# A change to a kernel

A Trainium2 kernel in Tile for eight cores. Each change is traced through the code before it is run; then its result is given, and at the end why.

## The inputs

From the reference program:

~~~python
kernel_name = 'mk_audio_tower_d1_tok_audfeat512_r4_936d05'
~~~

The reference program's inputs, by name, type and shape, before any split over the cores:

~~~text
x: bfloat16 [64, 32, 250]
L0_tok_W_ve: bfloat16 [128, 32]
L0_tok_b_ve: bfloat16 [128]
L0_tok_W_lin: bfloat16 [128, 128]
L0_tok_b_lin: bfloat16 [128]
L0_attn_w_qkv: bfloat16 [384, 128]
L0_attn_w_out: bfloat16 [128, 128]
L0_attn_b_out: bfloat16 [128]
L0_ffn_attn_w: bfloat16 [128, 1]
L0_ffn_attn_b: bfloat16 [1]
L0_ffn_gate_w: bfloat16 [128, 8]
L0_ffn_gate_b: bfloat16 [8]
L0_ffn_w1: bfloat16 [8, 128, 512]
L0_ffn_b1: bfloat16 [8, 512]
L0_ffn_w2: bfloat16 [8, 512, 128]
L0_ffn_b2: bfloat16 [8, 128]
~~~

## The kernel

This version passes the check below.

~~~python
import math
from contextlib import ExitStack
import numpy as np
import ml_dtypes
import concourse.bass as bass
import concourse.tile as tile
from concourse import mybir
from concourse.libnrt import (
    PhysicalAddress,
    get_dma_mask_from_physical,
    logical_to_physical_core_id,
)
F32 = mybir.dt.float32
BF = mybir.dt.bfloat16
U32 = mybir.dt.uint32
ACTF = mybir.ActivationFunctionType
ALU = mybir.AluOpType
AX = mybir.AxisListType
T = 250
HT = 125
D = 128
NB = 8
NH = 8
NE = 8
ALPHA = 0.1
DECAY = -math.log(0.9)
EPS = 1e-5
LIMIT = 64.0
def input_shard_spec():
    return {"x": (("core_a", "core_b", "hbm"), None, None)}
def _smoothing():
    a = np.zeros((T, T))
    a[0, 0] = 1.0
    for t in range(1, T):
        a[t] = (1 - ALPHA) * a[t - 1]
        a[t, t] += ALPHA
    m = 0.5 * (a + a[::-1, ::-1])
    d = np.zeros((T, T))
    for t in range(1, T):
        d[t, t] = 1.0
        d[t, t - 1] = -1.0
    return m @ d
def _consts():
    p = np.arange(128)
    eye = np.eye(128)
    cen = eye - 1.0 / 128
    mdt = _smoothing().T
    md = np.zeros((128, 2, T))
    md[:HT] = mdt.reshape(2, HT, T).transpose(1, 0, 2)
    diag = np.zeros((128, HT))
    k = np.arange(HT)
    diag[:HT] = np.exp(DECAY * np.maximum(k[:, None] - k[None, :], 0))
    q = np.arange(T)
    fq = np.zeros((128, T))
    fk = np.zeros((128, T))
    for j in range(4):
        r = 32 * j + 16
        fq[r] = 1.0
        fk[r] = np.where(q < HT, -q, 0)
        fq[r + 1] = (q >= HT)
        fk[r + 1] = np.where(q >= HT, -q, 0)
        fq[r + 2] = np.where(q < HT, -q, 0)
        fk[r + 2] = (q >= HT)
        fk[r + 3] = 1.0
    row0 = np.zeros((128, T))
    row0[0] = 1.0
    oc = np.full((128, 2), 1.0 / 128)
    dadd = np.zeros((128, HT))
    dadd[:HT] = np.maximum(k[:, None] - k[None, :], 0)
    bm = (p[:, None] // 32 == p[None, :] // 32).astype(float)
    a = np.concatenate([eye, cen, md.reshape(128, 2 * T)], axis=1)
    b = np.concatenate([diag, p[:, None], fq, fk, row0, oc, dadd, np.zeros((128, 1)), bm], axis=1)
    return a.astype(ml_dtypes.bfloat16), b.astype(ml_dtypes.bfloat16)
def kernel(tc, ins, outs):
    nc = tc.nc
    PE, DVE, ACT, POOL, SP = nc.tensor, nc.vector, nc.scalar, nc.gpsimd, nc.sync
    out = outs[0]
    ca_np, cb_np = _consts()
    ca_d = nc.inline_tensor(ca_np, name="const_a")
    cb_d = nc.inline_tensor(cb_np, name="const_b")
    with ExitStack() as st:
        cp = st.enter_context(tc.sbuf_pool(name="consts", bufs=1))
        wk = st.enter_context(tc.sbuf_pool(name="work", bufs=2))
        ps_sc = st.enter_context(tc.psum_pool(name="ps_sc", bufs=2))
        ps_o = st.enter_context(tc.psum_pool(name="ps_o", bufs=1))
        ps_m = st.enter_context(tc.psum_pool(name="ps_m", bufs=3))
        psum_of = (ps_m, "m")
        def mt(shape, dt, name):
            return psum_of[0].tile(shape, dt, name=name, tag=psum_of[1])
        nc.scalar.preload_act_table_set("exp_and_others")
        x_sb = cp.tile([128, 2, T], BF, name="x_sb")
        SP.dma_start(out=x_sb[:], in_=ins["x"][:, :, :].rearrange("(g b) c t -> (b c) g t", g=2))
        ca = cp.tile([128, 256 + 2 * T], BF, name="ca")
        ACT.dma_start(out=ca[:], in_=ca_d[:, :])
        ident = ca[:, 0:128]
        cen = ca[:, 128:256]
        mdt = ca[:, 256:].rearrange("p (c t) -> p c t", c=2)
        wlin = cp.tile([128, 128], BF, name="wlin")
        ACT.dma_start(out=wlin[:], in_=ins["L0_tok_W_lin"][:, :])
        wve = cp.tile([128, 32], BF, name="wve")
        ACT.dma_start(out=wve[:], in_=ins["L0_tok_W_ve"][:, :])
        wqkv = cp.tile([128, 3, 128], BF, name="wqkv")
        SP.dma_start(out=wqkv[:], in_=ins["L0_attn_w_qkv"][:, :].rearrange("(i o) h -> o i h", i=3))
        cb = cp.tile([128, 126 + 3 * T + 2 + HT + 1 + 128], BF, name="cb")
        SP.dma_start(out=cb[:], in_=cb_d[:, :])
        ediag = cb[0:HT, 0:HT]
        fq = cb[:, 126:126 + T]
        fk = cb[:, 126 + T:126 + 2 * T]
        row0 = cb[:, 126 + 2 * T:126 + 3 * T]
        dadd = cb[0:HT, 126 + 3 * T + 2:126 + 3 * T + 2 + HT]
        bmask = cb[:, 126 + 3 * T + 3 + HT:]
        onec = cb[:, 126 + 3 * T:126 + 3 * T + 1]
        bcol = cp.tile([128, 3], BF, name="bcol")
        for i, nm in enumerate(["L0_tok_b_ve", "L0_tok_b_lin", "L0_attn_b_out"]):
            SP.dma_start(out=bcol[:, i:i + 1], in_=ins[nm][:].rearrange("(p o) -> p o", o=1))
        wout = cp.tile([128, 128], BF, name="wout")
        SP.dma_start(out=wout[:], in_=ins["L0_attn_w_out"][:, :])
        aw = cp.tile([128, 1], BF, name="aw")
        SP.dma_start(out=aw[:], in_=ins["L0_ffn_attn_w"][:, :])
        gw_b = cp.tile([128, NE], BF, name="gw_b")
        SP.dma_start(out=gw_b[:], in_=ins["L0_ffn_gate_w"][:, :])
        gb_b = cp.tile([128, NE], BF, name="gb_b")
        SP.dma_start(
            out=gb_b[:],
            in_=ins["L0_ffn_gate_b"][:].rearrange("(o e) -> o e", o=1).to_broadcast([128, NE]),
        )
        w2p = cp.tile([128, 4, 256], BF, name="w2p")
        POOL.memset(w2p[:], 0.0)
        wq_p = cp.tile([128, 8, 32], BF, name="wq_p")
        POOL.memset(wq_p[:], 0.0)
        wk_p = cp.tile([128, 8, 32], BF, name="wk_p")
        POOL.memset(wk_p[:], 0.0)
        brow = cp.tile([128, 128], BF, name="brow")
        POOL.memset(brow[:], 0.0)
        NQ = 3
        qpads, vaugs = [], []
        for i in range(NQ):
            qp = cp.tile([128, 2, 4, T], BF, name=f"qpad{i}")
            (POOL if i == 0 else DVE).memset(qp[:], 0.0)
            qpads.append(qp)
            va = cp.tile([HT, 2, NH, 17], BF, name=f"vaug{i}")
            POOL.memset(va[:, :, :, 16:17], 1.0)
            vaugs.append(va)
        mhalf = cp.tile([HT, 4], F32, name="mhalf")
        POOL.memset(mhalf[:], -0.5)
        b1p = cp.tile([128, 512], BF, name="b1p")
        DVE.memset(b1p[:], 0.0)
        b2p = cp.tile([128, 128], BF, name="b2p")
        DVE.memset(b2p[:], 0.0)
        SP.dma_start(out=b1p[0:NE, :], in_=ins["L0_ffn_b1"][:, :])
        SP.dma_start(out=b2p[0:NE, :], in_=ins["L0_ffn_b2"][:, :])
        NH_BUF = 3
        hbufs = []
        for i in range(NH_BUF):
            hb = cp.tile([128, 4, 256], BF, name=f"hbuf{i}")
            POOL.memset(hb[:, :, T:256], 0.0)
            hbufs.append(hb)
        fqb = cp.tile([128, NB, 2, T], BF, name="fqb")
        POOL.tensor_copy(fqb[:].rearrange("p b g t -> p (b g) t"), fq.unsqueeze(1).to_broadcast([128, 2 * NB, T]))
        w1s = [cp.tile([128, 512], BF, name=f"w1s{i}") for i in range(2 * NB)]
        w2s = [cp.tile([128, 4, 128], BF, name=f"w2s{i}") for i in range(2 * NB)]
        xT_ps = mt([HT, 2, 2, 128], BF, "xT_ps")
        for g in range(2):
            for c in range(2):
                PE.transpose(xT_ps[:, c, g, :], x_sb[:, g, c * HT:(c + 1) * HT], ident)
        xT = cp.tile([HT, 2, 2, 128], BF, name="xT")
        ACT.copy(xT[:], xT_ps[:])
        for i, dst in enumerate([wq_p, wk_p]):
            t_ps = mt([128, 128], F32, "wt_ps")
            PE.matmul(t_ps[:], lhsT=wqkv[:, i, :], rhs=ident, start=True, stop=True)
            DVE.tensor_copy(dst[:, :, 0:16], t_ps[:].rearrange("p (h d) -> p h d", h=8))
        wl_ps = mt([128, 256], F32, "wl_ps")
        PE.matmul(wl_ps[:], lhsT=wlin[:], rhs=ca[:, 0:256], start=True, stop=True)
        wl = cp.tile([128, 256], BF, name="wl")
        DVE.tensor_copy(wl[:], wl_ps[:])
        wve4 = cp.tile([128, 4, 32], BF, name="wve4")
        DVE.tensor_copy(wve4[:], wve[:].unsqueeze(1).to_broadcast([128, 4, 32]))
        xs_ps = mt([128, 2, T], F32, "xs_ps")
        for g in range(2):
            for c in range(2):
                PE.matmul(
                    xs_ps[:, g, :], lhsT=xT[:, c, g, :], rhs=mdt[0:HT, c, :],
                    start=(g == 0 and c == 0), stop=(c == 1), skip_group_check=True,
                )
        xs = cp.tile([128, 2, T], BF, name="xs")
        ACT.copy(xs[:], xs_ps[:])
        w2_ps = mt([128, 256], F32, "w2_ps")
        PE.matmul(w2_ps[:], lhsT=wve4[:].rearrange("p a b -> p (a b)"), rhs=wl[:], start=True, stop=True)
        for s in range(4):
            if s < 2:
                DVE.tensor_copy(w2p[32 * s:32 * s + 32, s, :], w2_ps[32 * s:32 * s + 32, :])
            else:
                ACT.copy(w2p[32 * s:32 * s + 32, s, :], w2_ps[32 * s:32 * s + 32, :])
        def prep_bias():
            bt_ps = mt([128, 4], F32, "bt_ps")
            PE.matmul(bt_ps[:, 0:1], lhsT=wl[:, 0:128], rhs=bcol[:, 0:1], start=True, stop=False, skip_group_check=True)
            PE.matmul(bt_ps[:, 0:1], lhsT=ident, rhs=bcol[:, 1:2], start=False, stop=True, skip_group_check=True)
            PE.matmul(bt_ps[:, 1:2], lhsT=wl[:, 0:128], rhs=bcol[:, 0:1], start=False, stop=False, skip_group_check=True)
            PE.matmul(bt_ps[:, 1:2], lhsT=ident, rhs=bcol[:, 1:2], start=False, stop=False, skip_group_check=True)
            PE.matmul(bt_ps[:, 1:2], lhsT=ident, rhs=bcol[:, 2:3], start=False, stop=True, skip_group_check=True)
            DVE.tensor_copy(btok[:], bt_ps[:, 0:2])
            bc_ps = mt([128, 2], F32, "bc_ps")
            PE.matmul(bc_ps[:], lhsT=cen, rhs=btok[:], start=True, stop=True)
            DVE.tensor_copy(bc[:], bc_ps[:])
        btok = cp.tile([128, 2], BF, name="btok")
        bc = cp.tile([128, 2], F32, name="bc")
        def prep_v():
            t_ps = mt([128, 128], F32, "wt_ps")
            PE.matmul(t_ps[:], lhsT=wqkv[:, 2, :], rhs=ident, start=True, stop=True)
            DVE.tensor_copy(wv[:], t_ps[:])
        def prep_rest():
            wo_ps = mt([128, 256], F32, "wo_ps")
            PE.matmul(wo_ps[:], lhsT=wout[:], rhs=ca[:, 0:256], start=True, stop=True)
            DVE.tensor_copy(wo[:], wo_ps[:])
            br_ps = mt([1, 128], F32, "br_ps")
            PE.matmul(br_ps[:], lhsT=btok[:, 1:2], rhs=ident, start=True, stop=True)
            DVE.tensor_copy(brow[0:1, :], br_ps[:])
            DVE.tensor_copy(awb[:], aw[:].to_broadcast([128, 128]))
            DVE.tensor_copy(gaw[:, 0:NE], gw_b[:])
            DVE.tensor_copy(gaw[:, NE:NE + 1], aw[:])
            DVE.tensor_copy(gb[:], gb_b[:])
            DVE.tensor_copy(iota[:], cb[:, 125:126])
        wv = cp.tile([128, 128], BF, name="wv")
        wo = cp.tile([128, 256], BF, name="wo")
        awb = cp.tile([128, 128], BF, name="awb")
        gaw = cp.tile([128, NE + 1], BF, name="gaw")
        gb = cp.tile([128, NE], F32, name="gb")
        iota = cp.tile([128, 1], F32, name="iota")
        def layernorm(src_ps, bias_col, dst, sq_eng, own=''):
            hc = wk.tile([128, 2, T], BF, name="hc", tag="hc" + own, bufs=3)
            ACT.activation(hc[:], src_ps[:, :, :], ACTF.Identity, bias=bias_col)
            yield 1
            sq = wk.tile([128, 2, T], BF, name="sq", tag="sq" + own)
            sq_eng.tensor_tensor(out=sq[:], in0=hc[:], in1=hc[:], op=ALU.mult)
            yield 1
            var_ps = mt([HT, 4], F32, "var_ps")
            for i in range(2):
                for c in range(2):
                    PE.matmul(
                        var_ps[:, 2 * i + c:2 * i + c + 1], lhsT=sq[:, i, c * HT:(c + 1) * HT],
                        rhs=onec, start=(i == 0 and c == 0), stop=True, skip_group_check=True,
                    )
            yield 1
            var = wk.tile([HT, 4], F32, name="var", tag="var" + own)
            DVE.tensor_scalar(out=var[:], in0=var_ps[:], scalar1=EPS, scalar2=None, op0=ALU.add)
            rs = wk.tile([HT, 4], BF, name="rs", tag="rs" + own)
            POOL.tensor_tensor(out=rs[:], in0=var[:], in1=mhalf[:], op=ALU.pow)
            yield 2
            rb_ps = mt([128, 2, T], F32, "rb_ps")
            for i in range(2):
                for c in range(2):
                    PE.matmul(
                        rb_ps[:, i, c * HT:(c + 1) * HT],
                        lhsT=rs[:, 2 * i + c:2 * i + c + 1].to_broadcast([HT, 128]),
                        rhs=ident[0:HT, 0:HT], start=(i == 0 and c == 0), stop=True, skip_group_check=True,
                    )
            yield 1
            DVE.tensor_tensor(out=dst[:], in0=hc[:], in1=rb_ps[:, :, :], op=ALU.mult)
        flag = cp.tile([1, 1], U32, name="flag")
        def guard_check():
            gm = []
            for w_p in (wq_p, wk_p):
                g_ps = mt([128, 2, 128], F32, "gm_ps")
                for g in range(2):
                    w = w_p[:, 4 * g:4 * g + 4, :].rearrange("p a b -> p (a b)")
                    PE.matmul(g_ps[:, g, :], lhsT=w, rhs=w, start=(g == 0), stop=True, skip_group_check=True)
                g_sb = wk.tile([128, 2, 128], BF, name="gm", tag="gm")
                DVE.tensor_tensor(out=g_sb[:], in0=g_ps[:], in1=bmask.unsqueeze(1).to_broadcast([128, 2, 128]), op=ALU.mult)
                gm.append(g_sb)
            yield 1
            bs = []
            for x, y in ((0, 1), (1, 0)):
                b_ps = mt([128, 2, 128], F32, "gb_ps")
                for g in range(2):
                    PE.matmul(b_ps[:, g, :], lhsT=gm[x][:, g, :], rhs=gm[y][:, g, :],
                              start=(g == 0), stop=True, skip_group_check=True)
                b_sb = wk.tile([128, 2, 128], BF, name="gB", tag="gB")
                ACT.copy(b_sb[:], b_ps[:])
                bs.append(b_sb)
            yield 1
            b2_ps = []
            for x, y in ((1, 0), (0, 1)):
                b_ps = mt([128, 2, 128], F32, "gb2_ps")
                for g in range(2):
                    PE.matmul(b_ps[:, g, :], lhsT=bs[x][:, g, :], rhs=bs[y][:, g, :],
                              start=(g == 0), stop=True, skip_group_check=True)
                b2_ps.append(b_ps)
            b2 = wk.tile([128, 2, 128], F32, name="gB2", tag="gB2", bufs=1)
            ACT.copy(b2[:], b2_ps[0][:])
            yield 1
            rows = wk.tile([128, 2], F32, name="rows", tag="rows", bufs=1)
            prod = wk.tile([128, 2, 128], F32, name="prod", tag="prod", bufs=1)
            for g in range(2):
                DVE.scalar_tensor_tensor(out=prod[:, g, :], in0=b2[:, g, :], scalar=1.0, in1=b2_ps[1][:, g, :],
                                         op0=ALU.mult, op1=ALU.mult, accum_out=rows[:, g:g + 1])
            hm = wk.tile([128, 4], F32, name="hm", tag="hm", bufs=1)
            DVE.tensor_copy(hm[:], bmask[:, 0::32])
            yield 1
            tr_ps = mt([1, 2, 4], F32, "tr_ps")
            for g in range(2):
                PE.matmul(tr_ps[:, g, :], lhsT=rows[:, g:g + 1], rhs=hm[:], start=(g == 0), stop=True, skip_group_check=True)
            yield 1
            ok = wk.tile([1, 8], F32, name="ok", tag="ok", bufs=1)
            DVE.tensor_scalar(out=ok[:], in0=tr_ps[:].rearrange("p g h -> p (g h)"), scalar1=(4.0 * LIMIT / D) ** 8,
                              scalar2=None, op0=ALU.is_le)
            okm = wk.tile([1, 1], F32, name="okm", tag="okm", bufs=1)
            DVE.tensor_reduce(out=okm[:], in_=ok[:], axis=AX.X, op=ALU.min)
            DVE.tensor_scalar(out=flag[:], in0=okm[:], scalar1=-1.0, scalar2=1.0, op0=ALU.mult, op1=ALU.add)
        def true_row_max():
            nonlocal psum_of
            psum_of = (ps_sc, "sc")
            mm = cp.tile([HT, 2, 2, 4, 32], BF, name="mm")
            DVE.memset(mm[:], 0.0)
            with tc.For_i(0, 4, 1) as i:
                h_ps = mt([128, 2, T], F32, "h_ps")
                for a in range(2):
                    PE.matmul(h_ps[:, a, :], lhsT=w2p[:, bass.ds(i, 1), 128:256].rearrange("p s o -> p (s o)"),
                              rhs=xs[:, a, :], start=(a == 0), stop=True, skip_group_check=True)
                nx = wk.tile([128, 2, T], BF, name="nx", tag="nx", bufs=1)
                for _ in layernorm(h_ps, bc[:, 0:1], nx, DVE, 'x'):
                    pass
                for a in range(2):
                    q_ps = mt([128, 2, T], F32, "q_ps")
                    k_ps = mt([128, 2, T], F32, "k_ps")
                    for g in range(2):
                        PE.matmul(q_ps[:, g, :], lhsT=wq_p[:, 4 * g:4 * g + 4, :].rearrange("p a b -> p (a b)"),
                                  rhs=nx[:, a, :], start=(g == 0), stop=True, skip_group_check=True)
                        PE.matmul(k_ps[:, g, :], lhsT=wk_p[:, 4 * g:4 * g + 4, :].rearrange("p a b -> p (a b)"),
                                  rhs=nx[:, a, :], start=(g == 0), stop=True, skip_group_check=True)
                    qx = wk.tile([128, 2, T], BF, name="qx", tag="qx", bufs=1)
                    DVE.scalar_tensor_tensor(
                        out=qx[:], in0=q_ps[:], scalar=1.0 / (4.0 * DECAY),
                        in1=fq.unsqueeze(1).to_broadcast([128, 2, T]), op0=ALU.mult, op1=ALU.add,
                    )
                    kx = wk.tile([128, 2, T], BF, name="kx", tag="kx", bufs=1)
                    DVE.tensor_tensor(out=kx[:], in0=k_ps[:], in1=fk.unsqueeze(1).to_broadcast([128, 2, T]), op=ALU.add)
                    qp = qpads[0]
                    for j in range(4):
                        DVE.tensor_copy(qp[32 * j:32 * j + 32, :, j, :], qx[32 * j:32 * j + 32, :, :])
                    for g in range(2):
                        for j in range(4):
                            for c in range(2):
                                e_ps = mt([HT, T], F32, "e_ps")
                                PE.matmul(e_ps[:], lhsT=qp[:, g, j, c * HT:(c + 1) * HT], rhs=kx[:, g, :],
                                          start=True, stop=False, skip_group_check=True)
                                PE.matmul(e_ps[:, c * HT:(c + 1) * HT], lhsT=dadd, rhs=ident[0:HT, 0:HT],
                                          start=False, stop=True, skip_group_check=True)
                                DVE.tensor_reduce(out=mm[:, c, g, j, 19:20], in_=e_ps[:], axis=AX.X, op=ALU.max, negate=True)
                    f_ps = mt([128, 2, T], F32, "f_ps")
                    for g in range(2):
                        for c in range(2):
                            PE.matmul(f_ps[:, g, c * HT:(c + 1) * HT], lhsT=mm[:, c, g].rearrange("p a b -> p (a b)"),
                                      rhs=ident[0:HT, 0:HT], start=(g == 0 and c == 0), stop=True, skip_group_check=True)
                    DVE.tensor_tensor(
                        out=fqb[:, bass.ds(i + 4 * a, 1), :, :].rearrange("p b g t -> p (b g) t"), in0=f_ps[:],
                        in1=fq.unsqueeze(1).to_broadcast([128, 2, T]), op=ALU.add,
                    )
            psum_of = (ps_m, "m")
        n1 = [cp.tile([128, 2, T], BF, name=f"n1_{p}") for p in range(NB // 2)]
        n2 = [cp.tile([128, 2, T], BF, name=f"n2_{p}") for p in range(NB // 2)]
        attnT = [cp.tile([128, T], BF, name=f"attnT{b}") for b in range(NB)]
        oh = cp.tile([128, NB, 2], BF, name="oh")
        b1c = cp.tile([128, 4, NB], F32, name="b1c")
        gts = cp.tile([128, NB, 2], F32, name="gts")
        idx = cp.tile([128, NB, 8], U32, name="idx")
        def stage_ln1(p):
            h_ps = mt([128, 2, T], F32, "h_ps")
            for i in range(2):
                b = 2 * p + i
                PE.matmul(
                    h_ps[:, i, :], lhsT=w2p[:, b % 4, 128:256], rhs=xs[:, b // 4, :],
                    start=(i == 0), stop=True, skip_group_check=True,
                )
            yield 1
            yield from layernorm(h_ps, bc[:, 0:1], n1[p], DVE)
        qkv = {}
        def stage_qkv(b):
            nT = n1[b // 2][:, b % 2, :]
            q_ps = mt([128, 2, T], F32, "q_ps")
            for g in range(2):
                PE.matmul(
                    q_ps[:, g, :], lhsT=wq_p[:, 4 * g:4 * g + 4, :].rearrange("p a b -> p (a b)"), rhs=nT,
                    start=(g == 0), stop=True, skip_group_check=True,
                )
            yield 1
            q_sb = wk.tile([128, 2, T], BF, name="q_sb", tag="q_sb")
            DVE.scalar_tensor_tensor(
                out=q_sb[:], in0=q_ps[:], scalar=1.0 / (4.0 * DECAY),
                in1=fqb[:, b, :, :], op0=ALU.mult, op1=ALU.add,
            )
            qp = qpads[b % NQ]
            for j in range(4):
                if b == 0 and j % 2:
                    ACT.copy(qp[32 * j:32 * j + 32, :, j, :], q_sb[32 * j:32 * j + 32, :, :])
                else:
                    POOL.tensor_copy(qp[32 * j:32 * j + 32, :, j, :], q_sb[32 * j:32 * j + 32, :, :])
            k_ps = mt([128, 2, T], F32, "k_ps")
            for g in range(2):
                PE.matmul(
                    k_ps[:, g, :], lhsT=wk_p[:, 4 * g:4 * g + 4, :].rearrange("p a b -> p (a b)"), rhs=nT,
                    start=(g == 0), stop=True, skip_group_check=True,
                )
            yield 1
            k_sb = wk.tile([128, 2, T], BF, name="k_sb", tag="k_sb", bufs=3)
            DVE.tensor_tensor(
                out=k_sb[:], in0=k_ps[:], in1=fk.unsqueeze(1).to_broadcast([128, 2, T]), op=ALU.add
            )
            va = vaugs[b % NQ]
            qkv[b] = (qp, k_sb, va)
            v_ps = mt([HT, 2, 128], F32, "v_ps")
            for c in range(2):
                PE.matmul(
                    v_ps[:, c, :], lhsT=nT[:, c * HT:(c + 1) * HT], rhs=wv[:],
                    start=(c == 0), stop=True, skip_group_check=True,
                )
            yield 1
            DVE.tensor_copy(va[:, :, :, 0:16], v_ps[:].rearrange("p c (h d) -> p c h d", h=8))
        tiles = {}
        outs_ps = {}
        def score(t):
            b, c, g = t // 4, t // 2 % 2, t % 2
            qp, k_sb, _ = qkv[b]
            sc = ps_sc.tile([128, 2, 512], F32, name="sc", tag="sc")
            for jj in range(2):
                PE.matmul(
                    sc[0:HT, jj, 0:500], lhsT=k_sb[:, g, c * HT:(c + 1) * HT],
                    rhs=qp[:, g, 2 * jj:2 * jj + 2, :].rearrange("p a t -> p (a t)"),
                    start=True, stop=not diag_on_pe(t), skip_group_check=True,
                )
            if diag_on_pe(t):
                for jj in range(2):
                    PE.matmul(
                        sc[0:HT, jj, 0:500].rearrange("p (a t) -> p a t", a=2)[:, :, c * HT:(c + 1) * HT],
                        lhsT=ident[0:HT, 0:HT], rhs=dadd.unsqueeze(1).to_broadcast([HT, 2, HT]),
                        start=False, stop=True, skip_group_check=True,
                    )
            tiles[t] = sc
        def diag_on_pe(t):
            return t // 2 % 2 == 1
        def expo(t):
            sc = tiles[t]
            pt = wk.tile([HT, 4, T], BF, name="pt", tag="pt", bufs=5)
            ACT.activation(
                pt[:].rearrange("p (a j) t -> p a (j t)", a=2), sc[0:HT, :, 0:500], ACTF.Exp, scale=DECAY
            )
            tiles[t] = pt
        def diag(t):
            if diag_on_pe(t):
                return
            c = t // 2 % 2
            pt = tiles[t]
            DVE.tensor_tensor(
                out=pt[:, :, c * HT:(c + 1) * HT], in0=pt[:, :, c * HT:(c + 1) * HT],
                in1=ediag.unsqueeze(1).to_broadcast([HT, 4, HT]), op=ALU.mult,
            )
        def pv(t):
            b, c, g = t // 4, t // 2 % 2, t % 2
            va = qkv[b][2]
            if t % 4 == 0:
                outs_ps[b] = ps_o.tile([128, 2, NH, 17], F32, name="po", tag="po")
            po, pt = outs_ps[b], tiles.pop(t)
            for j in range(4):
                h = 4 * g + j
                for qc in range(2):
                    PE.matmul(
                        po[:, qc, h, :], lhsT=pt[:, j, 122 * qc:122 * qc + 128], rhs=va[:, c, h, :],
                        start=(c == 0 and g == 0 and j == 0 and qc == 0), stop=(c == 1),
                        skip_group_check=True,
                    )
        def attn_out(b):
            po = outs_ps.pop(b)
            rec = wk.tile([128, 2, NH], F32, name="rec", tag="rec")
            DVE.reciprocal(rec[:], po[:, :, :, 16])
            a_sb = wk.tile([128, 2, NH, 16], BF, name="a_sb", tag="a_sb")
            DVE.tensor_tensor(
                out=a_sb[:], in0=po[:, :, :, 0:16], in1=rec[:].unsqueeze(3).to_broadcast([128, 2, NH, 16]),
                op=ALU.mult,
            )
            yield 1
            at_ps = mt([128, 2, 128], BF, "at_ps")
            for qc in range(2):
                PE.transpose(at_ps[:, qc, :], a_sb[:, qc].rearrange("p h d -> p (h d)"), ident)
            yield 1
            DVE.tensor_copy(attnT[b][:, 0:HT], at_ps[:, 0, 0:HT])
            DVE.tensor_copy(attnT[b][:, HT:T], at_ps[:, 1, 3:128])
        def stage_post(p):
            r_ps = mt([128, 2, T], F32, "r_ps")
            for i in range(2):
                b = 2 * p + i
                PE.matmul(r_ps[:, i, :], lhsT=w2p[:, b % 4, 128:256], rhs=xs[:, b // 4, :],
                          start=(i == 0), stop=False, skip_group_check=True)
                PE.matmul(r_ps[:, i, :], lhsT=wo[:, 128:256], rhs=attnT[b][:],
                          start=False, stop=True, skip_group_check=True)
            yield 1
            yield from layernorm(r_ps, bc[:, 1:2], n2[p], DVE)
            yield 1
            s_ps = mt([128, 2, T], F32, "s_ps")
            PE.matmul(s_ps[:].rearrange("p a t -> p (a t)"), lhsT=awb[:],
                      rhs=n2[p][:].rearrange("p a t -> p (a t)"), start=True, stop=True)
            gs_ps = mt([HT, 2, 2, 9], F32, "gs_ps")
            for i in range(2):
                for c in range(2):
                    PE.matmul(gs_ps[:, i, c, :], lhsT=n2[p][:, i, c * HT:(c + 1) * HT], rhs=gaw[:],
                              start=(i == 0 and c == 0), stop=True, skip_group_check=True)
            yield 1
            mx_s = wk.tile([128, 2], F32, name="mx_s", tag="mx_s")
            DVE.tensor_reduce(out=mx_s[:], in_=s_ps[:], axis=AX.X, op=ALU.max)
            g_sb = wk.tile([HT, 2, 2, 9], F32, name="g_sb", tag="g_sb")
            DVE.tensor_copy(g_sb[:], gs_ps[:])
            sd = wk.tile([HT, 2, 2], F32, name="sd", tag="sd")
            DVE.tensor_tensor(out=sd[:], in0=g_sb[:, :, :, 8], in1=mx_s[0:HT, :].unsqueeze(2).to_broadcast([HT, 2, 2]),
                              op=ALU.subtract)
            DVE.memset(g_sb[:, :, :, 8], 1.0)
            yield 1
            th = half_tanh(sd[:].rearrange("p i c -> p (i c)"), HT, 4)
            yield 1
            e = wk.tile([HT, 4], F32, name="e", tag="e")
            exp_of_tanh(e[:], th, HT, 4)
            yield 1
            lg_ps = mt([128, 2, 9], F32, "lg_ps")
            for i in range(2):
                for c in range(2):
                    PE.matmul(lg_ps[:, i, :], lhsT=e[:, 2 * i + c:2 * i + c + 1].to_broadcast([HT, 128]),
                              rhs=g_sb[:, i, c, :], start=(i == 0 and c == 0), stop=(c == 1), skip_group_check=True)
            yield 1
            n, b0 = 2, 2 * p
            rse = wk.tile([128, 2, 1], F32, name="rse", tag="rse")
            DVE.reciprocal(rse[:], lg_ps[:, :, 8:9])
            lg = wk.tile([128, n, NE], F32, name="lg", tag="lg")
            for i in range(2):
                DVE.scalar_tensor_tensor(out=lg[:, i, :], in0=lg_ps[:, i, 0:8], scalar=rse[:, i, :], in1=gb[:],
                                         op0=ALU.mult, op1=ALU.add)
            mx = wk.tile([128, n, 8], F32, name="mx", tag=f"mx{n}")
            bs = [b0, b0 + 1]
            for i, b in enumerate(bs):
                DVE.max(mx[:, i, :], lg[:, i, :])
            for i, b in enumerate(bs):
                DVE.max_index(idx[:, b, :], mx[:, i, :], lg[:, i, :])
                for k in range(2):
                    ex_id = SP.value_load(idx[0:1, b, k:k + 1], min_val=0, max_val=NE - 1)
                    SP.dma_start(
                        out=w1s[2 * b + k][:],
                        in_=ins["L0_ffn_w1"][bass.ds(ex_id, 1), :, :].rearrange("e d h -> d (e h)"),
                    )
                    SP.dma_start(
                        out=w2s[2 * b + k][:],
                        in_=ins["L0_ffn_w2"][bass.ds(ex_id, 1), :, :].rearrange("e (p c) o -> p (e c) o", c=4),
                    )
            df = wk.tile([128, n * 8], F32, name="df", tag=f"df{n}")
            DVE.tensor_tensor(out=df[:].rearrange("p (a e) -> p a e", a=n), in0=mx[:],
                              in1=mx[:, :, 0:1].to_broadcast([128, n, 8]), op=ALU.subtract)
            idf = wk.tile([128, n, 2], F32, name="idf", tag=f"idf{n}")
            DVE.tensor_copy(idf[:], idx[:, b0:b0 + n, 0:2])
            DVE.tensor_scalar(out=oh[:, b0:b0 + n, :], in0=idf[:], scalar1=iota[:], scalar2=None, op0=ALU.is_equal)
            yield 1
            th = half_tanh(df[:], 128, n * 8)
            bs_ps = mt([128, 4, n], F32, "bs_ps")
            for c in range(4):
                PE.matmul(bs_ps[:, c, :], lhsT=b1p[:, c::4], rhs=oh[:, b0:b0 + n, 1],
                          start=(c == 0), stop=True, skip_group_check=True)
            yield 1
            DVE.tensor_copy(b1c[:, :, b0:b0 + n], bs_ps[:])
            ex = wk.tile([128, n, 8], F32, name="ex", tag=f"ex{n}")
            exp_of_tanh(ex[:].rearrange("p a e -> p (a e)"), th, 128, n * 8)
            z = wk.tile([128, n], F32, name="z", tag=f"z{n}")
            DVE.tensor_reduce(out=z[:], in_=ex[:], axis=AX.X, op=ALU.add)
            z2 = wk.tile([128, n], F32, name="z2", tag=f"z2{n}")
            DVE.tensor_tensor(out=z2[:], in0=ex[:, :, 0], in1=ex[:, :, 1], op=ALU.add)
            z3 = wk.tile([128, n], F32, name="z3", tag=f"z3{n}")
            DVE.scalar_tensor_tensor(out=z3[:], in0=z[:], scalar=1e-9, in1=z2[:], op0=ALU.mult, op1=ALU.add)
            rz = wk.tile([128, n], F32, name="rz", tag=f"rz{n}")
            DVE.reciprocal(rz[:], z3[:])
            DVE.tensor_tensor(out=gts[:, b0:b0 + n, :], in0=ex[:, :, 0:2],
                              in1=rz[:].unsqueeze(2).to_broadcast([128, n, 2]), op=ALU.mult)
        def half_tanh(src, m, n):
            th = wk.tile([m, n], F32, name="th", tag=f"th{n}")
            ACT.activation(th[:], src, ACTF.Tanh, scale=0.5)
            return th
        def exp_of_tanh(dst, th, m, n):
            den = wk.tile([m, n], F32, name="den", tag=f"den{n}")
            DVE.tensor_scalar(out=den[:], in0=th[:], scalar1=-1.0, scalar2=1.0, op0=ALU.mult, op1=ALU.add)
            rden = wk.tile([m, n], F32, name="rden", tag=f"rden{n}")
            DVE.reciprocal(rden[:], den[:])
            DVE.scalar_tensor_tensor(out=dst, in0=th[:], scalar=1.0, in1=rden[:], op0=ALU.add, op1=ALU.mult)
        def ffn_hidden(b, k):
            nT = n2[b // 2][:, b % 2, :]
            w1k = w1s[2 * b + k]
            h_ps = ps_sc.tile([128, 2, 512], F32, name="h_ps", tag="sc")
            for c in range(4):
                o = h_ps[:, c // 2, (c % 2) * T:(c % 2) * T + T]
                PE.matmul(o, lhsT=w1k[:, c::4], rhs=nT, start=(c % 2 == 0), stop=(k == 1), skip_group_check=True)
                if k == 0:
                    PE.matmul(o, lhsT=b1p[:, c::4], rhs=oh[:, b, 0:1].to_broadcast([128, T]),
                              start=False, stop=True, skip_group_check=True)
            return h_ps
        def ffn_gelu(b, k, h_ps):
            h_sb = hbufs[(2 * b + k) % NH_BUF]
            if k == 0:
                ACT.activation(
                    h_sb[:, :, 0:T].rearrange("p (a j) t -> p a j t", a=2),
                    h_ps[:, :, 0:500].rearrange("p a (j t) -> p a j t", j=2), ACTF.Gelu,
                )
            else:
                for c in range(4):
                    ACT.activation(h_sb[:, c, 0:T], h_ps[:, c // 2, (c % 2) * T:(c % 2) * T + T], ACTF.Gelu,
                                   bias=b1c[:, c, b:b + 1])
            return h_sb
        def ffn_out(b, k, h_sb, y_ps):
            for j in range(2):
                for c in range(4):
                    PE.matmul(
                        y_ps[:, k, j, :], lhsT=h_sb[:, c, j::2], rhs=w2s[2 * b + k][:, c, :],
                        start=(k == 0 and c == 0 and j == 0), stop=False, skip_group_check=True,
                    )
                PE.matmul(y_ps[:, k, j, :], lhsT=oh[:, b, k:k + 1].to_broadcast([128, 128]), rhs=b2p[:],
                          start=False, stop=True, skip_group_check=True)
        def ffn_residual(b):
            r_ps = mt([HT, 2, 128], F32, "r1_ps")
            for j in range(2):
                PE.matmul(r_ps[:, j, :], lhsT=xs[:, b // 4, j::2], rhs=w2p[:, b % 4, 0:128],
                          start=(j == 0), stop=False, skip_group_check=True)
                PE.matmul(r_ps[:, j, :], lhsT=attnT[b][:, j::2], rhs=wo[:, 0:128],
                          start=False, stop=False, skip_group_check=True)
                PE.matmul(r_ps[:, j, :], lhsT=row0[:, 0:HT], rhs=brow[:],
                          start=False, stop=True, skip_group_check=True)
            return r_ps
        def ffn_gelu_out(y_ps):
            eo = wk.tile([HT, 2, 256], BF, name="eo", tag="eo")
            ACT.activation(eo[:], y_ps[0:HT].rearrange("p k j o -> p k (j o)"), ACTF.Gelu)
            return eo
        def ffn_combine(b, eo, r_ps):
            acc = wk.tile([HT, 256], F32, name="acc", tag="acc")
            DVE.scalar_tensor_tensor(
                out=acc[:], in0=eo[:, 0, :], scalar=gts[0:HT, b, 0:1], in1=r_ps[:].rearrange("p j o -> p (j o)"),
                op0=ALU.mult, op1=ALU.add,
            )
            r = round_of(b)
            DVE.scalar_tensor_tensor(
                out=o_sb[r][:, b - R0[r], :], in0=eo[:, 1, :], scalar=gts[0:HT, b, 1:2], in1=acc[:],
                op0=ALU.mult, op1=ALU.add,
            )
        RN = [4, 2, 1, 1]
        R0 = [sum(RN[:r]) for r in range(len(RN))]
        o_sb = [cp.tile([HT, n, 256], BF, name=f"o_sb{r}") for r, n in enumerate(RN)]
        gath = [cp.tile([HT, 8, n, 256], BF, name=f"gath{r}") for r, n in enumerate(RN)]
        out_v = out[:, :, :].rearrange("(r b) (p j) o -> p r b (j o)", r=8, j=2)
        def round_of(b):
            return max(r for r in range(len(RN)) if R0[r] <= b)
        with tc.collective(
            replica_groups=[list(range(8))], shared_outs=[g[:] for g in gath], sems=len(RN)
        ) as cc:
            E = mybir.EngineType
            with tc.manual_schedule(engines={E.Activation, E.PE, E.DVE, E.Pool, E.SP}):
                side = []
                def start(gen, delay=0):
                    side.append([delay, gen])
                def tick():
                    for task in list(side):
                        task[0] -= 1
                        if task[0] <= 0:
                            try:
                                task[0] = next(task[1])
                            except StopIteration:
                                side.remove(task)
                def drain(gen):
                    for _ in gen:
                        pass
                ln0, ln1, gc = stage_ln1(0), stage_ln1(1), guard_check()
                next(gc)
                prep_bias()
                next(ln0)
                next(ln0)
                next(gc)
                next(ln0)
                next(ln0)
                next(gc)
                next(ln0)
                next(ln1)
                next(ln1)
                next(gc)
                next(gc)
                next(ln0)
                prep_v()
                next(ln1)
                drain(gc)
                drain(ln0)
                next(ln1)
                next(ln1)
                unsafe = nc.values_load(flag[0:1, 0:1], min_val=0, max_val=1)
                with tc.If(unsafe > 0):
                    true_row_max()
                drain(stage_qkv(0))
                start(ln1)
                NT = 4 * NB
                POST_AT = {8 * p + 12: p for p in range(NB // 2)}
                score(0)
                t = 0
                units = [(b, k) for b in range(NB) for k in range(2)]
                NU = len(units)
                ys, hps, hsb, eos, res = {}, {}, {}, {}, {}
                while t < NT + NU + 3:
                    u = t - NT + 1
                    if t == 0:
                        start(stage_qkv(1))
                    if t == 3:
                        prep_rest()
                    if t in (0, 8):
                        start(stage_ln1(2 if t == 0 else 3))
                    if t % 4 == 3 and t // 4 + 2 < NB:
                        start(stage_qkv(t // 4 + 2))
                    if t + 1 < NT:
                        score(t + 1)
                    if t < NT:
                        expo(t)
                    if t >= 5 and (t - 5) % 4 == 0 and (t - 5) // 4 < NB:
                        start(attn_out((t - 5) // 4))
                    if t in (12, 20, 28, 34):
                        start(stage_post((t - 12) // 8 if t < 34 else 3))
                    if 0 <= t - 1 < NT:
                        diag(t - 1)
                    if 0 <= t - 2 < NT:
                        pv(t - 2)
                    if 0 <= u < NU:
                        hps[u] = ffn_hidden(*units[u])
                    if 0 <= u - 1 < NU:
                        hsb[u - 1] = ffn_gelu(*units[u - 1], hps.pop(u - 1))
                    b = (u - 4) // 2
                    done = u >= 4 and u % 2 == 0 and b < NB
                    if done:
                        eos[b] = ffn_gelu_out(ys.pop(b))
                        res[b] = ffn_residual(b)
                    if 0 <= u - 2 < NU:
                        bb, k = units[u - 2]
                        if k == 0:
                            ys[bb] = mt([128, 2, 2, 128], F32, "y_ps")
                        ffn_out(bb, k, hsb.pop(u - 2), ys[bb])
                    tick()
                    if u > 0:
                        tick()
                    if done:
                        ffn_combine(b, eos.pop(b), res.pop(b))
                        finish_batch(tc, cc, b, RN, R0, o_sb, gath, out_v)
                    t += 1
def finish_batch(tc, cc, b, RN, R0, o_sb, gath, out_v):
    for r, n in enumerate(RN):
        if b == R0[r] + n - 1:
            send(tc, cc, r, R0[r], n, o_sb, gath, out_v)
def send(tc, cc, r, b0, n, o_sb, gath, out_v):
    nc = tc.nc
    for arm in tc.SwitchCoreId([mybir.EngineType.Pool, mybir.EngineType.SP], n=256):
        rank = arm.logical % 8
        base = arm.logical - rank
        par = arm.node_id_4 & 1
        phys0 = logical_to_physical_core_id(base, par, trn_type="TRN2")
        if rank == 0:
            total = sum(
                bin(get_dma_mask_from_physical(logical_to_physical_core_id(base + k, par, trn_type="TRN2"), phys0)).count("1")
                for k in range(1, 8)
            )
            nc.sync.dma_start(out=out_v[:, 0, b0:b0 + n, :], in_=o_sb[r][:])
            if r == 0:
                cc.wait_entry_barrier(synchronizes=[g[:] for g in gath])
            cc.wait_inc(cc.sems[r], total, acquire=[gath[r][:]])
            for i in range(n):
                nc.sync.dma_start(out=out_v[:, 1:8, b0 + i, :], in_=gath[r][:, 1:8, i, :])
        else:
            me = int(arm) % 128
            pa = PhysicalAddress.from_phys(phys0)
            cc.remote_dma(
                gath[r][:, rank], o_sb[r][:], remote_sem=cc.sems[r], pid=pa.pnc, routing_id=pa.rid,
                dma_engine_mask=get_dma_mask_from_physical(me, phys0),
            )
~~~

## The check

Each version is built for the chip and then run in the instruction-level simulator with its race detector on. The run must end, and the outputs must be finite and agree with the reference within bounds. A version can fail by a data race, a semaphore race, a deadlock, NaN or inf, wrong values, a read of memory that it has not written, or a refusal by the build. The simulator fills memory that was never written with NaN and refuses most reads of bytes that still belong to an earlier tile. Tile gives a tile its slot at its first write; tiles of one tag take their slots in the order in which the code first writes them, while other ready work may be reordered; a deadlock over slots is found when the kernel is built.

## Change 1, to the kernel above

~~~diff
--- before.py
+++ after.py
@@ -383,17 +383,12 @@
                     start=(g == 0), stop=True, skip_group_check=True,
                 )
             yield 1
-            q_sb = wk.tile([128, 2, T], BF, name="q_sb", tag="q_sb")
+            q_sb = wk.tile([128, 2, T], BF, name="q_sb", tag="q_sb", bufs=3)
             DVE.scalar_tensor_tensor(
                 out=q_sb[:], in0=q_ps[:], scalar=1.0 / (4.0 * DECAY),
                 in1=fqb[:, b, :, :], op0=ALU.mult, op1=ALU.add,
             )
-            qp = qpads[b % NQ]
-            for j in range(4):
-                if b == 0 and j % 2:
-                    ACT.copy(qp[32 * j:32 * j + 32, :, j, :], q_sb[32 * j:32 * j + 32, :, :])
-                else:
-                    POOL.tensor_copy(qp[32 * j:32 * j + 32, :, j, :], q_sb[32 * j:32 * j + 32, :, :])
+            qp = q_sb
             k_ps = mt([128, 2, T], F32, "k_ps")
             for g in range(2):
                 PE.matmul(
@@ -421,11 +416,11 @@
             b, c, g = t // 4, t // 2 % 2, t % 2
             qp, k_sb, _ = qkv[b]
             sc = ps_sc.tile([128, 2, 512], F32, name="sc", tag="sc")
-            for jj in range(2):
+            for j in range(4):
                 PE.matmul(
-                    sc[0:HT, jj, 0:500], lhsT=k_sb[:, g, c * HT:(c + 1) * HT],
-                    rhs=qp[:, g, 2 * jj:2 * jj + 2, :].rearrange("p a t -> p (a t)"),
-                    start=True, stop=not diag_on_pe(t), skip_group_check=True,
+                    sc[0:HT, j // 2, (j % 2) * T:(j % 2) * T + T],
+                    lhsT=k_sb[32 * j:32 * j + 32, g, c * HT:(c + 1) * HT], rhs=qp[32 * j:32 * j + 32, g, :],
+                    start=j % 2 == 0, stop=not diag_on_pe(t), skip_group_check=True,
                 )
             if diag_on_pe(t):
                 for jj in range(2):
~~~

### Trace

1. The diff, in order.
   - Hunk 1a: `q_sb` goes from the pool default of 2 buffers to `bufs=3`; tag "q_sb", shape [128, 2, 250] BF.
   - Hunk 1b: the copies from `q_sb` into `qpads[b % NQ]` on POOL and ACT go, and `qp = q_sb`.
   - Hunk 2: `score` replaces two 128-row matmuls of 500 columns by four matmuls on partitions `32 * j:32 * j + 32`, 250 columns each, into `sc[0:HT, j // 2, (j % 2) * T:...]`, with `start=j % 2 == 0`. The PSUM tag is "sc" in `ps_sc`, two banks per tile.

2. Space for hunk 1a. One more `q_sb` is 2 * 250 * 2 = 1000 bytes per partition, about 1 KiB with padding. The large resident tiles are `gath` 32768 B, `w1s` 16384 B, `w2s` 16384 B, `qpads` 12000 B and `fqb` 8000 B. Usable space is about 208 KiB, and the rest of the lists comes nowhere near closing that gap. Closed.

3. Slots of `q_sb`: can batch b+3 overwrite batch b while `score` still reads it? `stage_qkv(0)` is drained before the loop, batch 1 starts at t=0, batch 2 at t=3, batch 3 at t=7, and the last, batch 7, at t=23.
   - Batch 3 takes batch 0's slot. Batch 0 is read by `score(0)` to `score(3)`, and `score(3)` is written in the code at t=2.
   - In the middle, batch 5 starts at t=15 and takes batch 2's slot; the last read of batch 2 is `score(11)`, at t=10.
   - Batch 7 starts at t=23 and takes batch 4's slot; the last read is `score(19)`, at t=18.
   Every last read precedes the reusing write in program order, so the release wait points backwards and no slot cycle forms. `k_sb`, with `bufs=3`, has the same lifetimes. Closed.

4. Who writes the bytes `score` now reads? The `DVE.scalar_tensor_tensor` with `out=q_sb[:]` writes all 128 partitions and all 2 * 250 columns. `qkv[b] = (qp, k_sb, va)` carries that tile to `score`. For score(4), written at t=3, batch 1's stage started at t=0; it yields after the q matmul (tick t=0), after the k matmul (t=1) and after the v matmul (t=2), so `qkv[1]` exists. No unwritten read.

5. Removed copies: does another reader need them? `qpads[0]` is still written and read in `true_row_max`, which does its own `DVE.tensor_copy(qp[32 * j...])`. The other pads are memset and unread. The remaining DVE-to-PE edge on `q_sb` is tracked by Tile through the tile. Nothing is left waiting on a deleted instruction.

6. Is the 32-row product the same number? Formerly head j's rhs held q only in rows 32j to 32j+31, with zeros elsewhere from the pad memset, so the 128-row contraction reduced to those rows. `wq_p` gives 16 data rows per head, and `fq`/`fk` have their extra rows at `r = 32 * j + 16` to r+3, inside the same block. Rows r+4 to r+15 are zero in both. The values agree, if each matmul lands as written.

7. Operand legality. lhsT is [32, 125], rhs [32, 250], and both start at partition 0, 32, 64 or 96, the four legal row positions. The output is 125 partitions from 0, so column position 0. Offsets are 0 or 250 fp32, ending at 500 of 512, one bank each. No refusal follows.

8. Accumulation bits. In bank 0, j=0 with start clears the bank and overwrites columns 0-249; j=1 without start finds columns 250-499 clear and overwrites. Bank 1 repeats this with j=2 and j=3. For odd c, e.g. t=2, the `dadd` matmuls then add over both halves with `start=False`. In issue order the flags are right. This rests on the writes being kept apart, which is the next question.

9. Are the two matmuls of one bank kept apart? For score(0):
   - j=0: lhsT and rhs on partitions 0-31, row tile 0, bank 0, columns 0-249, output partitions 0-124.
   - j=1: partitions 32-63, row tile 32, the same bank, columns 250-499, the same output partitions.
   - j=2 and j=3: row tiles 64 and 96, both in bank 1.
   The Trainium skill's TensorEngine page states that tiles at different row positions run concurrently, starting about 4 ns apart; a stream of 250 columns lasts far longer, about 104 ns at 2.4 GHz. So j=0 and j=1 write bank 0 together, in all four quadrants.

10. Do disjoint columns save it? The Trainium skill's PSUM page says two TensorE writes from different row tiles of one tiling mode into one bank and quadrant raise `PSUM_COLLISION` at four or more fp32 columns per matmul, and that software must synchronize them. Here there are 250 columns. Bank and quadrant decide, not address. Disjoint columns are no defence.

11. Does something else order them? Both are PE instructions inside the `for j in range(4)` loop, back to back, with no wait or other instruction between. Tile gives two TensorE instructions queue order only, and that does not cover different row tiles. In-order completion of MATMULs does not help either, since the streams overlap in time. The exposed pair appears in every `score(t)`, from t=0 to t=31, twice per tile.

12. Did the replaced code have this? Its two score matmuls read all 128 rows and wrote separate banks (`sc[0:HT, jj, ...]`). The `dadd` matmul uses 125 rows, the full row span. The other matmuls sharing a bank, such as `xs_ps` and `var_ps`, contract over 125 or 128 rows. Row tiles are new with this hunk.

13. Remaining places. `expo` reads `sc[0:HT, :, 0:500]`, all written, after Tile's PE-to-ACT wait. `pv`, `diag` and the send code are unchanged. The semaphores of `cc` are untouched.

14. Weighing: buffers, flags, values and shapes close. What stays open is the pair j=0/j=1 in bank 0, and j=2/j=3 in bank 1, concurrent row tiles with nothing ordering their writes. It is met at `score(0)`, before any output. Wrong sums could be a downstream symptom, but the bank conflict comes first. The forecast is a failure by a PSUM bank conflict between PE writes, reported as a data race.

Verdict before the run: it fails with a data race (chance of passing: 9 in 100).

### Result

The version failed with a data race.

~~~text
concourse.bass_interp.WorkerRaceCondition: Worker process crashed during simulation: 1 (exit code 1), 2 (exit code 1), 3 (exit code 1), 4 (exit code 1), 5 (exit code 1), 6 (exit code 1), 7 (exit code 1), 8 (exit code 1)
Worker 1 raised bass_rust.PsumBankConflict: PSUM bank conflict (core 0): PE WRITE(sc_603) and the earlier PE WRITE(sc_603) both use PSUM bank 0, partitions 0-31, and nothing orders them: the earlier instruction is PE instruction #110 and engine PE is only synchronized with PE instructions through #104. PSUM collision: two Tensor Engine matmuls from different row tiles (stationary operands at SBUF partitions 0 and 32, tiling mode 32x128) write the same PSUM bank quadrant (partitions 0-124 and 0-124) without ordering. The PE array runs different row tiles of one tiling mode concurrently; on trn2 [cut]
Prior Instruction I-604 :  PE Matmult wait:S[Activation_88]>=10 out=[dt.float32@sc_603_set:[[1024, 125], [1, 250]]] in=[dt.bfloat16@q_sb_592_set:[[500, 32], [1, 250]], dt.bfloat16@k_sb_597_set:[[500, 32], [1, 125]]] start_tensor_calc=True stop_tensor_calc=True tile_size=(32, 128) tile_position=(0, 0) ldweights=False  layer=timed_kernel
Current Instruction I-605 :  PE Matmult out=[dt.float32@sc_603_set+250:[[1024, 125], [1, 250]]] in=[dt.bfloat16@q_sb_592_set+16000:[[500, 32], [1, 250]], dt.bfloat16@k_sb_597_set+16000:[[500, 32], [1, 125]]] start_tensor_calc=False stop_tensor_calc=True tile_size=(32, 128) tile_position=(32, 0) ldweights=False  layer=timed_kernel
Prior Instruction Traceback:
File "kernel.py", line 691, in kernel
score(0)
File "kernel.py", line 420, in score
PE.matmul(
~~~

## Trying a fix

Step 9 found this fault: I-604 and I-605 are j=0 and j=1 of `score(0)`, at SBUF partitions 0 and 32, both in bank 0; the second writes from column 250. Each bank needs one row tile, so a unit should take two row blocks for both groups.

~~~diff
--- before.py
+++ after.py
@@ -418,7 +418,8 @@
             sc = ps_sc.tile([128, 2, 512], F32, name="sc", tag="sc")
             for j in range(4):
+                r = 32 * (2 * g + j // 2)
                 PE.matmul(
                     sc[0:HT, j // 2, (j % 2) * T:(j % 2) * T + T],
-                    lhsT=k_sb[32 * j:32 * j + 32, g, c * HT:(c + 1) * HT], rhs=qp[32 * j:32 * j + 32, g, :],
+                    lhsT=k_sb[r:r + 32, j % 2, c * HT:(c + 1) * HT], rhs=qp[r:r + 32, j % 2, :],
                     start=j % 2 == 0, stop=not diag_on_pe(t), skip_group_check=True,
                 )
@@ -456,5 +457,5 @@
             po, pt = outs_ps[b], tiles.pop(t)
             for j in range(4):
-                h = 4 * g + j
+                h = 4 * (j % 2) + 2 * g + j // 2
                 for qc in range(2):
                     PE.matmul(
~~~

Each bank of `sc` now takes both 250-column halves from one row tile, where queue order suffices. `pv` maps the four slices to heads 0, 4, 1, 5 and then 2, 6, 3, 7, so all eight are covered and its first start still comes first. PSUM and SBUF totals stay. The remaining risk is the 125-row `dadd` matmul, which follows 32-row matmuls in the same bank in another tiling mode; the reported rule concerns one mode only. Chance of passing: 80 in 100.

The patched version passed the check.

The pass confirms that one row tile per bank removes the conflict, and that `pv` reads the regrouped heads correctly. The 125-row `dadd` matmul after 32-row ones also passed; the patched version was not run on a chip. It cures the fault by structure, adds no wait and gives up no part of the change. A unit no longer covers one group, and `qpads[1]` and `qpads[2]` are still filled though unread.

## Why change 1 failed

The deciding rule is in the message and on the Trainium skill's PSUM page: different row tiles of one tiling mode that write one bank quadrant with nothing ordering them can collide, whether or not their columns are disjoint. The page measured error 1004 at four or more fp32 columns, so a chip would be harmed too. The original kernel was protected because its two score matmuls used all 128 rows and separate banks.

The trace in hindsight. Step 9 decided it, by placing j=0 and j=1 in one bank from different row tiles; steps 10 and 11 closed off disjoint columns and queue order. The pass of the patched version bears out steps 2, 3, 4 and 7 on space, slots, written bytes and operand positions, since it keeps `bufs=3`, `qp = q_sb` and the 32-row operands. Its values passed as well, which supports the argument of step 6 for each head and that of step 8 for two halves of a bank. The second pair that step 9 named, j=2 and j=3 in bank 1, was never reached in the failing run. In the patched version both pairs still share a bank, but each pair now uses one row block, for groups 0 and 1.

To carry over. When a full-row matmul is split into matmuls on different row tiles, such as 32-row blocks, check that matmuls from different row tiles of one tiling mode do not write the same PSUM bank and quadrant with nothing that orders them: PE queue order and disjoint columns do not separate different row tiles of one tiling mode.
